# Edge scatter stage: the rank mask of the VectorE same-bucket count is served from PSUM instead of SBUF

A Trainium2 kernel in raw Bass, reviewed for correctness before it was run.

## The reference

~~~python
import numpy as np
import jax
import jax.numpy as jnp
def _softmax(x, axis=-1):
    return jax.nn.softmax(x, axis=axis)
def _gelu(x):
    return jax.nn.gelu(x, approximate=True)
def _silu(x):
    return jax.nn.silu(x)
def _sigmoid(x):
    return jax.nn.sigmoid(x)
def _layernorm(x, axis=-1, eps=1e-05):
    m = jnp.mean(x, axis=axis, keepdims=True)
    v = jnp.var(x, axis=axis, keepdims=True)
    return (x - m) / jnp.sqrt(v + eps)
def _scatter_add(tgt, idx, src, axis=0):
    return tgt.at[idx].add(src)
def _segment_sum(src, seg, n):
    return jax.ops.segment_sum(src, seg, n)
kernel_name = 'mk_gnn_resnorm_d4_gnn_r8_8fa63c'
def setup_inputs(seed: int=0):
    np.random.seed(seed)
    _w = jnp.asarray
    def _rec_inputs():
        import jax
        import jax.numpy as jnp
        _gk = jax.random.key(seed)
        x = -0.000202 + 1 * jax.random.normal(jax.random.fold_in(_gk, 1), (6250, 128), jnp.float32)
        _s = jax.random.randint(jax.random.fold_in(_gk, 2), (50000,), 0, 6250, jnp.int32)
        _d = jax.random.randint(jax.random.fold_in(_gk, 3), (50000,), 0, 6250, jnp.int32)
        _loop = jnp.arange(6250, dtype=jnp.int32)
        src = jnp.concatenate([_s, _d, _loop])
        dst = jnp.concatenate([_d, _s, _loop])
        _o = jnp.argsort(dst, stable=True)
        src = src[_o]
        dst = dst[_o]
        edge_attr_128 = -4.21973e-05 + 0.999841 * jax.random.normal(jax.random.fold_in(_gk, 11), (106250, 128), jnp.float32)
        edge_attr_16 = -1.02531e-05 + 0.999808 * jax.random.normal(jax.random.fold_in(_gk, 12), (106250, 16), jnp.float32)
        edge_attr_64 = 7.68618e-05 + 1.00005 * jax.random.normal(jax.random.fold_in(_gk, 13), (106250, 64), jnp.float32)
        return (x, src, dst, edge_attr_128, edge_attr_16, edge_attr_64)
    x, src, dst, edge_attr_128, edge_attr_16, edge_attr_64 = _rec_inputs()
    def _L0_gnn_setup():
        import jax, jax.numpy as jnp
        import numpy as np
        N, E, D, L = (6250, 75000, 128, 4)
        BN_EPS = 1e-05
        LN_EPS = 1e-05
        def _bn(h, g, b):
            m = h.mean(axis=0)
            v = h.var(axis=0)
            return (h - m) * jax.lax.rsqrt(v + BN_EPS) * g + b
        def _ln(h, g, b):
            m = h.mean(axis=-1, keepdims=True)
            v = h.var(axis=-1, keepdims=True)
            return (h - m) * jax.lax.rsqrt(v + LN_EPS) * g + b
        key = jax.random.key(seed)
        ks = jax.random.split(key, 8)
        s = 0.08
        return {'x': jax.random.normal(ks[0], (N, D), dtype=jnp.float32), 'edge_index': jax.random.randint(ks[1], (2, E), 0, N, dtype=jnp.int64), 'eps': jnp.zeros((L,), jnp.float32), 'W1': jax.random.normal(ks[2], (L, D, D), dtype=jnp.float32) * s, 'b1': jnp.zeros((L, D), jnp.float32), 'bn1_g': jnp.ones((L, D), jnp.float32), 'bn1_b': jnp.zeros((L, D), jnp.float32), 'W2': jax.random.normal(ks[3], (L, D, D), dtype=jnp.float32) * s, 'b2': jnp.zeros((L, D), jnp.float32), 'bn2_g': jnp.ones((L, D), jnp.float32), 'bn2_b': jnp.zeros((L, D), jnp.float32), 'obn_g': jnp.ones((L, D), jnp.float32), 'obn_b': jnp.zeros((L, D), jnp.float32), 'ln_g': jnp.ones((D,), jnp.float32), 'ln_b': jnp.zeros((D,), jnp.float32), 'fp_W1': jax.random.normal(ks[4], (D, 2 * D), dtype=jnp.float32) * s, 'fp_b1': jnp.zeros((2 * D,), jnp.float32), 'fp_ln1_g': jnp.ones((2 * D,), jnp.float32), 'fp_ln1_b': jnp.zeros((2 * D,), jnp.float32), 'fp_W2': jax.random.normal(ks[5], (2 * D, D), dtype=jnp.float32) * s, 'fp_b2': jnp.zeros((D,), jnp.float32), 'fp_ln2_g': jnp.ones((D,), jnp.float32), 'fp_ln2_b': jnp.zeros((D,), jnp.float32)}
    _L0_gnn_all = _L0_gnn_setup()
    _L0_gnn_in = {k: v for k, v in _L0_gnn_all.items() if k in ('eps', 'W1', 'b1', 'bn1_g', 'bn1_b', 'W2', 'b2', 'bn2_g', 'bn2_b', 'obn_g', 'obn_b', 'ln_g', 'ln_b', 'fp_W1', 'fp_b1', 'fp_ln1_g', 'fp_ln1_b', 'fp_W2', 'fp_b2', 'fp_ln2_g', 'fp_ln2_b')}
    del _L0_gnn_all
    def _L1_gnn_setup():
        import jax, jax.numpy as jnp
        import numpy as np
        N_NODES = 12500
        N_EDGES = 125000
        IN_CH = 128
        OUT_CH = 128
        T_DIM = 64
        key = jax.random.key(seed)
        ks = jax.random.split(key, 9)
        x = jax.random.normal(ks[0], (N_NODES, IN_CH), dtype=jnp.float32)
        edge_index = jax.random.randint(ks[1], (2, N_EDGES), 0, N_NODES, dtype=jnp.int64)
        temporal_features = jax.random.normal(ks[2], (N_EDGES, T_DIM), dtype=jnp.float32)
        s = 1.0 / np.sqrt(IN_CH)
        st = 1.0 / np.sqrt(T_DIM)
        W_S_w = jax.random.uniform(ks[3], (OUT_CH, IN_CH), minval=-s, maxval=s, dtype=jnp.float32)
        W_S_b = jax.random.uniform(ks[4], (OUT_CH,), minval=-s, maxval=s, dtype=jnp.float32)
        W_T_w = jax.random.uniform(ks[5], (OUT_CH, IN_CH), minval=-s, maxval=s, dtype=jnp.float32)
        W_T_b = jax.random.uniform(ks[6], (OUT_CH,), minval=-s, maxval=s, dtype=jnp.float32)
        T_w = jax.random.uniform(ks[7], (OUT_CH, T_DIM), minval=-st, maxval=st, dtype=jnp.float32)
        T_b = jax.random.uniform(ks[8], (OUT_CH,), minval=-st, maxval=st, dtype=jnp.float32)
        return {'x': x, 'edge_index': edge_index, 'temporal_features': temporal_features, 'W_S_w': W_S_w, 'W_S_b': W_S_b, 'W_T_w': W_T_w, 'W_T_b': W_T_b, 'T_w': T_w, 'T_b': T_b}
    _L1_gnn_all = _L1_gnn_setup()
    _L1_gnn_in = {k: v for k, v in _L1_gnn_all.items() if k in ('W_S_w', 'W_S_b', 'W_T_w', 'W_T_b', 'T_w', 'T_b')}
    del _L1_gnn_all
    def _L2_gnn_setup():
        import jax, jax.numpy as jnp
        import numpy as np
        N, E, C, EC, L = (6250, 75000, 128, 16, 4)
        LN_EPS = 1e-05
        key = jax.random.key(seed)
        ks = jax.random.split(key, 10)
        return {'x': jax.random.normal(ks[0], (N, C), jnp.float32), 'edge_attr': jax.random.normal(ks[1], (E, EC), jnp.float32), 'We': jax.random.normal(ks[2], (EC, C), jnp.float32) / np.sqrt(EC).astype(np.float32), 'be': jnp.zeros((C,), jnp.float32), 'W1': jax.random.normal(ks[3], (L, C, C), jnp.float32) / np.sqrt(C).astype(np.float32), 'b1': jnp.zeros((L, C), jnp.float32), 'W2': jax.random.normal(ks[4], (L, C, C), jnp.float32) / np.sqrt(C).astype(np.float32), 'b2': jnp.zeros((L, C), jnp.float32), 'gamma': jnp.ones((L, C), jnp.float32), 'beta': jnp.zeros((L, C), jnp.float32), 'edge_index': jax.random.randint(ks[5], (2, E), 0, N, dtype=jnp.int32)}
    _L2_gnn_all = _L2_gnn_setup()
    _L2_gnn_in = {k: v for k, v in _L2_gnn_all.items() if k in ('We', 'be', 'W1', 'b1', 'W2', 'b2', 'gamma', 'beta')}
    del _L2_gnn_all
    def _L3_gnn_setup():
        import jax, jax.numpy as jnp
        import numpy as np
        NUM_HEADS = 8
        BN_EPS = 1e-05
        ATTN_EPS = 1e-06
        key = jax.random.key(seed)
        N, E, D = (6250, 75000, 128)
        ks = jax.random.split(key, 7)
        s = 1.0 / np.sqrt(D).astype(np.float32)
        return {'x': jax.random.normal(ks[0], (N, D), jnp.float32), 'edge_attr': jax.random.normal(ks[1], (E, D), jnp.float32), 'WQ': jax.random.normal(ks[2], (D, D), jnp.float32) * s, 'WK': jax.random.normal(ks[3], (D, D), jnp.float32) * s, 'WV': jax.random.normal(ks[4], (D, D), jnp.float32) * s, 'WE': jax.random.normal(ks[5], (D, D), jnp.float32) * s, 'bn_gamma': jnp.ones((D,), jnp.float32), 'bn_beta': jnp.zeros((D,), jnp.float32), 'edge_index': jax.random.randint(ks[6], (2, E), 0, N, dtype=jnp.int32)}
    _L3_gnn_all = _L3_gnn_setup()
    _L3_gnn_in = {k: v for k, v in _L3_gnn_all.items() if k in ('WQ', 'WK', 'WV', 'WE', 'bn_gamma', 'bn_beta')}
    del _L3_gnn_all
    return {'x': x, 'src': src, 'dst': dst, 'edge_attr_128': edge_attr_128, 'edge_attr_16': edge_attr_16, 'edge_attr_64': edge_attr_64, 'L0_gnn_eps': _L0_gnn_in['eps'], 'L0_gnn_W1': _L0_gnn_in['W1'], 'L0_gnn_b1': _L0_gnn_in['b1'], 'L0_gnn_bn1_g': _L0_gnn_in['bn1_g'], 'L0_gnn_bn1_b': _L0_gnn_in['bn1_b'], 'L0_gnn_W2': _L0_gnn_in['W2'], 'L0_gnn_b2': _L0_gnn_in['b2'], 'L0_gnn_bn2_g': _L0_gnn_in['bn2_g'], 'L0_gnn_bn2_b': _L0_gnn_in['bn2_b'], 'L0_gnn_obn_g': _L0_gnn_in['obn_g'], 'L0_gnn_obn_b': _L0_gnn_in['obn_b'], 'L0_gnn_ln_g': _L0_gnn_in['ln_g'], 'L0_gnn_ln_b': _L0_gnn_in['ln_b'], 'L0_gnn_fp_W1': _L0_gnn_in['fp_W1'], 'L0_gnn_fp_b1': _L0_gnn_in['fp_b1'], 'L0_gnn_fp_ln1_g': _L0_gnn_in['fp_ln1_g'], 'L0_gnn_fp_ln1_b': _L0_gnn_in['fp_ln1_b'], 'L0_gnn_fp_W2': _L0_gnn_in['fp_W2'], 'L0_gnn_fp_b2': _L0_gnn_in['fp_b2'], 'L0_gnn_fp_ln2_g': _L0_gnn_in['fp_ln2_g'], 'L0_gnn_fp_ln2_b': _L0_gnn_in['fp_ln2_b'], 'L1_gnn_W_S_w': _L1_gnn_in['W_S_w'], 'L1_gnn_W_S_b': _L1_gnn_in['W_S_b'], 'L1_gnn_W_T_w': _L1_gnn_in['W_T_w'], 'L1_gnn_W_T_b': _L1_gnn_in['W_T_b'], 'L1_gnn_T_w': _L1_gnn_in['T_w'], 'L1_gnn_T_b': _L1_gnn_in['T_b'], 'L2_gnn_We': _L2_gnn_in['We'], 'L2_gnn_be': _L2_gnn_in['be'], 'L2_gnn_W1': _L2_gnn_in['W1'], 'L2_gnn_b1': _L2_gnn_in['b1'], 'L2_gnn_W2': _L2_gnn_in['W2'], 'L2_gnn_b2': _L2_gnn_in['b2'], 'L2_gnn_gamma': _L2_gnn_in['gamma'], 'L2_gnn_beta': _L2_gnn_in['beta'], 'L3_gnn_WQ': _L3_gnn_in['WQ'], 'L3_gnn_WK': _L3_gnn_in['WK'], 'L3_gnn_WV': _L3_gnn_in['WV'], 'L3_gnn_WE': _L3_gnn_in['WE'], 'L3_gnn_bn_gamma': _L3_gnn_in['bn_gamma'], 'L3_gnn_bn_beta': _L3_gnn_in['bn_beta']}
def reference(x, src, dst, edge_attr_128, edge_attr_16, edge_attr_64, L0_gnn_eps, L0_gnn_W1, L0_gnn_b1, L0_gnn_bn1_g, L0_gnn_bn1_b, L0_gnn_W2, L0_gnn_b2, L0_gnn_bn2_g, L0_gnn_bn2_b, L0_gnn_obn_g, L0_gnn_obn_b, L0_gnn_ln_g, L0_gnn_ln_b, L0_gnn_fp_W1, L0_gnn_fp_b1, L0_gnn_fp_ln1_g, L0_gnn_fp_ln1_b, L0_gnn_fp_W2, L0_gnn_fp_b2, L0_gnn_fp_ln2_g, L0_gnn_fp_ln2_b, L1_gnn_W_S_w, L1_gnn_W_S_b, L1_gnn_W_T_w, L1_gnn_W_T_b, L1_gnn_T_w, L1_gnn_T_b, L2_gnn_We, L2_gnn_be, L2_gnn_W1, L2_gnn_b1, L2_gnn_W2, L2_gnn_b2, L2_gnn_gamma, L2_gnn_beta, L3_gnn_WQ, L3_gnn_WK, L3_gnn_WV, L3_gnn_WE, L3_gnn_bn_gamma, L3_gnn_bn_beta):
    import jax
    import jax.numpy as jnp
    def _L0_gnn_ref(x, edge_index, eps, W1, b1, bn1_g, bn1_b, W2, b2, bn2_g, bn2_b, obn_g, obn_b, ln_g, ln_b, fp_W1, fp_b1, fp_ln1_g, fp_ln1_b, fp_W2, fp_b2, fp_ln2_g, fp_ln2_b):
        import jax, jax.numpy as jnp
        import numpy as np
        N, E, D, L = (6250, 75000, 128, 4)
        BN_EPS = 1e-05
        LN_EPS = 1e-05
        def _bn(h, g, b):
            m = h.mean(axis=0)
            v = h.var(axis=0)
            return (h - m) * jax.lax.rsqrt(v + BN_EPS) * g + b
        def _ln(h, g, b):
            m = h.mean(axis=-1, keepdims=True)
            v = h.var(axis=-1, keepdims=True)
            return (h - m) * jax.lax.rsqrt(v + LN_EPS) * g + b
        src, dst = (edge_index[0], edge_index[1])
        for i in range(L):
            x_in = x
            agg = jax.ops.segment_sum(x[src], dst, num_segments=N)
            h = (1.0 + eps[i]) * x + agg
            h = jax.nn.relu(_bn(h @ W1[i] + b1[i], bn1_g[i], bn1_b[i]))
            h = _bn(h @ W2[i] + b2[i], bn2_g[i], bn2_b[i])
            if i < L - 1:
                h = jax.nn.relu(h)
            h = _bn(h, obn_g[i], obn_b[i])
            if i < L - 1:
                h = jax.nn.relu(h)
            x = h + x_in
        x = _ln(x, ln_g, ln_b)
        h = jax.nn.relu(_ln(x @ fp_W1 + fp_b1, fp_ln1_g, fp_ln1_b))
        h = jax.nn.relu(_ln(h @ fp_W2 + fp_b2, fp_ln2_g, fp_ln2_b))
        return h
    def _L1_gnn_ref(x, edge_index, temporal_features, W_S_w, W_S_b, W_T_w, W_T_b, T_w, T_b):
        import jax, jax.numpy as jnp
        import numpy as np
        N_NODES = 12500
        N_EDGES = 125000
        IN_CH = 128
        OUT_CH = 128
        T_DIM = 64
        num_nodes = x.shape[0]
        row, col = (edge_index[0], edge_index[1])
        self_features = x @ W_S_w.T + W_S_b
        neighbor_features = x[col] @ W_T_w.T + W_T_b
        temporal_encodings = temporal_features @ T_w.T + T_b
        messages = neighbor_features + temporal_encodings
        aggregated = jax.ops.segment_sum(messages, row, num_segments=num_nodes)
        return jax.nn.relu(self_features + aggregated)
    def _L2_gnn_ref(x, edge_attr, We, be, W1, b1, W2, b2, gamma, beta, edge_index):
        import jax, jax.numpy as jnp
        import numpy as np
        N, E, C, EC, L = (6250, 75000, 128, 16, 4)
        LN_EPS = 1e-05
        src = edge_index[0]
        dst = edge_index[1]
        ea = jax.nn.silu(edge_attr @ We + be)
        n = x.shape[0]
        for l in range(L):
            msg = jax.nn.relu(x[src] + ea)
            agg = jax.ops.segment_sum(msg, dst, num_segments=n)
            h = x + agg
            h = jax.nn.silu(h @ W1[l] + b1[l]) @ W2[l] + b2[l]
            y = x + h
            mu = y.mean(-1, keepdims=True)
            var = y.var(-1, keepdims=True)
            x = (y - mu) * jax.lax.rsqrt(var + LN_EPS) * gamma[l] + beta[l]
        return x
    def _L3_gnn_ref(x, edge_attr, WQ, WK, WV, WE, bn_gamma, bn_beta, edge_index):
        import jax, jax.numpy as jnp
        import numpy as np
        NUM_HEADS = 8
        BN_EPS = 1e-05
        ATTN_EPS = 1e-06
        N, D = x.shape
        H = NUM_HEADS
        dh = D // H
        Q = (x @ WQ).reshape(N, H, dh)
        K = (x @ WK).reshape(N, H, dh)
        V = (x @ WV).reshape(N, H, dh)
        Eh = (edge_attr @ WE).reshape(-1, H, dh)
        src, dst = (edge_index[0], edge_index[1])
        score = K[src] * Q[dst] / jnp.sqrt(jnp.float32(dh)) * Eh
        score = jnp.exp(jnp.clip(score.sum(-1, keepdims=True), -5.0, 5.0))
        msg = V[src] * score
        wV = jax.ops.segment_sum(msg, dst, num_segments=N)
        Z = jax.ops.segment_sum(score, dst, num_segments=N)
        h_attn = (wV / (Z + ATTN_EPS)).reshape(N, D)
        h = x + h_attn
        mean = h.mean(axis=0)
        var = jnp.mean((h - mean) ** 2, axis=0)
        return (h - mean) * jax.lax.rsqrt(var + BN_EPS) * bn_gamma + bn_beta
    edge_index = jnp.stack([src, dst])
    x = _layernorm(x + _L0_gnn_ref(x, edge_index, L0_gnn_eps, L0_gnn_W1, L0_gnn_b1, L0_gnn_bn1_g, L0_gnn_bn1_b, L0_gnn_W2, L0_gnn_b2, L0_gnn_bn2_g, L0_gnn_bn2_b, L0_gnn_obn_g, L0_gnn_obn_b, L0_gnn_ln_g, L0_gnn_ln_b, L0_gnn_fp_W1, L0_gnn_fp_b1, L0_gnn_fp_ln1_g, L0_gnn_fp_ln1_b, L0_gnn_fp_W2, L0_gnn_fp_b2, L0_gnn_fp_ln2_g, L0_gnn_fp_ln2_b), axis=-1)
    x = _layernorm(x + _L1_gnn_ref(x, edge_index, edge_attr_64, L1_gnn_W_S_w, L1_gnn_W_S_b, L1_gnn_W_T_w, L1_gnn_W_T_b, L1_gnn_T_w, L1_gnn_T_b), axis=-1)
    x = _layernorm(x + _L2_gnn_ref(x, edge_attr_16, L2_gnn_We, L2_gnn_be, L2_gnn_W1, L2_gnn_b1, L2_gnn_W2, L2_gnn_b2, L2_gnn_gamma, L2_gnn_beta, edge_index), axis=-1)
    x = _layernorm(x + _L3_gnn_ref(x, edge_attr_128, L3_gnn_WQ, L3_gnn_WK, L3_gnn_WV, L3_gnn_WE, L3_gnn_bn_gamma, L3_gnn_bn_beta, edge_index), axis=-1)
    return x
_drawn_inputs = setup_inputs
def setup_inputs(seed=0):
    import zlib
    import numpy as np
    out = dict(_drawn_inputs(seed))
    spreads = {'L0_gnn_eps': (0.0, 0.676),
     'L0_gnn_b1': (0.0, 0.8),
     'L0_gnn_bn1_g': (1.0, 0.2),
     'L0_gnn_bn1_b': (0.0, 0.1),
     'L0_gnn_b2': (0.0, 0.8),
     'L0_gnn_bn2_g': (1.0, 0.6),
     'L0_gnn_bn2_b': (0.0, 0.328),
     'L0_gnn_obn_g': (1.0, 0.2),
     'L0_gnn_obn_b': (0.0, 0.1),
     'L0_gnn_ln_g': (1.0, 0.2),
     'L0_gnn_ln_b': (0.0, 0.1),
     'L0_gnn_fp_b1': (0.0, 0.1),
     'L0_gnn_fp_ln1_g': (1.0, 0.2),
     'L0_gnn_fp_ln1_b': (0.0, 0.1),
     'L0_gnn_fp_b2': (0.0, 0.1),
     'L0_gnn_fp_ln2_g': (1.0, 0.2),
     'L0_gnn_fp_ln2_b': (0.0, 0.1),
     'L2_gnn_be': (0.0, 0.1),
     'L2_gnn_b1': (0.0, 0.8),
     'L2_gnn_b2': (0.0, 0.8),
     'L2_gnn_gamma': (1.0, 0.2),
     'L2_gnn_beta': (0.0, 0.1),
     'L3_gnn_bn_gamma': (1.0, 0.2),
     'L3_gnn_bn_beta': (0.0, 0.1)}
    factors = {'L1_gnn_W_S_b': 6.334}
    for name, (base, spread) in spreads.items():
        noise = np.random.default_rng([zlib.crc32(name.encode()), seed]).standard_normal(out[name].shape)
        drawn = base * np.exp(spread * noise) if base else spread * noise
        out[name] = jnp.asarray(drawn.astype(out[name].dtype))
    for name, factor in factors.items():
        out[name] = (out[name] * factor).astype(out[name].dtype)
    return out
~~~

## The kernel before

This version passed the check below.

Parts that the change does not touch are left out, as marked.

~~~python
from contextlib import ExitStack
import numpy as np
import concourse.bass as bass
from concourse import mybir
F32, I32, U8, U16 = mybir.dt.float32, mybir.dt.int32, mybir.dt.uint8, mybir.dt.uint16
BF16 = mybir.dt.bfloat16
ALU, ACT = mybir.AluOpType, mybir.ActivationFunctionType
PE_E, DVE_E, SP_E = mybir.EngineType.PE, mybir.EngineType.DVE, mybir.EngineType.SP
ds = bass.ds
N, E, D = 6250, 106250, 128
P = 128
LAYERS = 4
HEADS = 8
DH = D // HEADS
A16, A64 = 16, 64
A16_4 = 4 * (A16 + 1)
EPS = 1e-5
ATTN_EPS = 1e-6
TILES = -(-N // P)
PER = 4
RING = 4
COLS = -(-E // (P * PER * RING)) * PER * RING
E_PAD = COLS * P
LOADS = COLS // PER // RING
NT = 125
NTILES = N // NT
BKT = NTILES + 1
NODES_PAD = BKT * P
UNIT = 4
GSLOTS = P * UNIT
GROUPS = ((E + (UNIT - 1) * NTILES * NTILES) // UNIT + NTILES * (P - 1)) // P + 1
Q = 8
COPIES = 16
TRIPS = -(-GROUPS // (2 * Q)) * 2
GROUPS = TRIPS * Q
UNITS = GROUPS * P
SLOTS = UNITS * UNIT
SURE = E // GSLOTS
GCOLS = -(-GROUPS // P)
HB = 8
PIECES = 8
PGROUPS = GROUPS // PIECES
ATRIPS = GROUPS // RING
assert E_PAD - E <= GSLOTS and GROUPS % PIECES == 0 and GROUPS % RING == 0 and TILES * P // NT == NTILES
MAGIC = 12582912.0
FIFTHS = 5
FIFTH_W = NTILES // FIFTHS * D
EARLY = NTILES * (D - NT)
assert N <= NODES_PAD - EARLY
BLK = 2 * NT
NBLK = N // BLK
SLOTS_PS = 5
SWEEPS = NBLK // SLOTS_PS
AX = A64 + 2
REC = 328
AT_EH, AT_EA, AT_A64, AT_META = 0, D, 2 * D, 2 * D + AX
MSG_W = UNIT * D
XT, HT, AC, NA, RE = range(5)
SUMS_W = D + HEADS
# ... lines 60 to 78 left out
W_AT, W_N = weight_columns()
R_AT, R_N = row_columns()
C_AT, C_N = feature_columns()
# ... lines 82 to 140 left out
            self.n += 1
        else:
            self.k += 1
    def wait(self):
        self.eng.wait_ge(self.sem, self.n if self.base is None else self.base + self.k)
    def link(self, ins):
        self.mark(ins)
        self.wait()
    def trip(self, i, per):
        self.base, self.k = self.n + i * per, 0
    def leave(self, trips, per):
        assert self.k == per, (self.k, per)
        self.n, self.base = self.n + trips * per, None
def program(nc, A):
    ctx = ExitStack()
    with ctx:
        def sb(name, shape, dt=F32):
            return ctx.enter_context(nc.sbuf_tensor(name, shape, dt))
        def sem(name):
            return ctx.enter_context(nc.semaphore(name))
        def sems(name, n=RING):
            return [sem(f"{name}{k}") for k in range(n)]
        rec = nc.dram_tensor("rec", [SLOTS + GSLOTS, REC], F32).ap()
        pair_s = nc.dram_tensor("pair_s", [2 * UNITS, 2], I32).ap()
        node_row = {w: nc.dram_tensor(f"node_row_{w}", [UNITS], I32) for w in "ds"}
        msg_units = nc.dram_tensor("msg_units", [UNITS + P, MSG_W], F32).ap()
        tile_row = nc.dram_tensor("tile_row", [5, GCOLS, P], I32).ap()
        key_row = nc.dram_tensor("key_row", [E_PAD], U16).ap()
        dst_tile_row = nc.dram_tensor("dst_tile_row", [E_PAD], U8).ap()
        ea_units = nc.dram_tensor("ea_units", [UNITS, MSG_W], F32).ap()
        table = {"out": A["out"], "kv": nc.dram_tensor("kv_table", [N, 2 * D], F32).ap()}
        rec_units = rec.rearrange("(u j) w -> u (j w)", j=UNIT)
        rec_gpj = rec[0:SLOTS, :].rearrange("(g p j) w -> p g j w", p=P, j=UNIT)
        node_bytes = {w: node_row[w].bitcast(U8).ap() for w in "ds"}
        big = sb("big", [P, 5 * NODES_PAD])
        weights = sb("weights", [P, W_N])
        rows = sb("rows", [P, R_N])
        feats = sb("feats", [P, C_N])
        attr_w = sb("attr_w", [AX, D])
        node = {w: sb(f"node_{w}", [P, GROUPS * UNIT], U8) for w in "ds"}
        unit_at = {w: sb(f"unit_at_{w}", [P, GROUPS], I32) for w in "ds"}
        src_at = sb("src_at", [P, GROUPS * UNIT], I32)
        tile_at = sb("tile_at", [1, 5, GROUPS], I32)
        last_at = sb("last_at", [1, BKT], I32)
        gath = sb("gath", [P, Q, MSG_W])
        onehot = sb("onehot", [P, RING, GSLOTS])
        row_b = sb("row_b", [P, 2 * Q // RING, RING * GSLOTS], U8)
        idx_ring = sb("idx_ring", [P, RING, PER], I32)
        heads = sb("heads", [P, RING, PER * HEADS])
        iota = sb("iota", [P, P])
        part = sb("part", [P, 1])
        one = sb("one", [P, 1])
        ident = sb("ident", [P, P])
        stats = sb("stats", [P, NTILES * 6])
        st3 = stats[0:NT, :].rearrange("p (t s) -> p t s", s=6)
        mv = sb("mv", [P, NTILES * 3])
        mv3 = mv[:, :].rearrange("p (t s) -> p t s", s=3)
        scale = sb("scale", [P, NTILES])
        shift = sb("shift", [P, NTILES])
        eps1 = sb("eps1", [P, LAYERS])
        ps = ctx.enter_context(nc.psum_tensor("ps", [P, 8, 512], F32))
        def T(b, n=N, rows_=P):
            return big[0:rows_, b * NODES_PAD:b * NODES_PAD + n]
        def nat(b, w=D):
            return big[0:NT, b * NODES_PAD:b * NODES_PAD + NTILES * w].rearrange("p (t w) -> p t w", w=w)
        def weight(name, off=0, width=D):
            return weights[:, W_AT[name] + off:W_AT[name] + off + width]
        def row(name, width=D):
            name, l = name if isinstance(name, tuple) else (name, 0)
            at = R_AT[name] + l * D
            return rows[0:NT, at:at + width]
        def feat(name):
            return feats[:, C_AT[name]:C_AT[name] + 1]
        at = [0]
        def part_of_big(shape, start=None):
            if start is not None:
                at[0] = start
            n = int(np.prod(shape[1:]))
            v = big[0:shape[0], at[0]:at[0] + n]
            at[0] += n
            assert at[0] <= 5 * NODES_PAD
            if len(shape) == 5:
                v = v.rearrange("p (a b c d) -> p a b c d", a=shape[1], b=shape[2], c=shape[3])
            elif len(shape) == 4:
                v = v.rearrange("p (a b c) -> p a b c", a=shape[1], b=shape[2])
            elif len(shape) == 3:
                v = v.rearrange("p (a b) -> p a b", a=shape[1])
            return v
        meta_e = part_of_big([P, COLS, 3], HT * NODES_PAD).bitcast(I32)
        tiles_of_e = part_of_big([P, 2, COLS])
        tile_f = {w: tiles_of_e[:, k, :] for k, w in enumerate("ds")}
        oh_e = part_of_big([P, RING * PER * BKT]).bitcast(BF16)\
            .rearrange("p (r t k b) -> p r t k b", r=RING, t=2, k=PER)
        prod = part_of_big([P, PER, 2, BKT])
        look = part_of_big([P, PER, 2])
        rank_e = part_of_big([P, PER])
        unit_i = part_of_big([P, PER]).bitcast(I32)
        same = part_of_big([P, PER, PER * P])
        earlier = part_of_big([P, PER * P])
        lower = earlier[:, (PER - 1) * P:]
        before = part_of_big([P, P])
        ones = part_of_big([P, P])
        tab = part_of_big([BKT, 2, 2 * BKT])
        turned_e = part_of_big([BKT, 2, PER * P])
        tile_b = part_of_big([BKT, RING, PER * P // 4]).bitcast(U8)
        key_b = part_of_big([P, RING, PER * P // 2]).bitcast(U16)
        a16_w = part_of_big([A16_4, PER, D])
        assert at[0] <= NA * NODES_PAD
        blank = part_of_big([P, UNIT, REC], RE * NODES_PAD)
        attr_t = part_of_big([P, RING, PER * P])
        a16_t = gath[0:A16_4, 0:RING, 0:P]
        key_i = {w: part_of_big([P, COLS]).bitcast(I32) for w in "ds"}
        key_f = part_of_big([P, COLS])
        assert at[0] <= 5 * NODES_PAD
        rec_r = part_of_big([P, RING, PER, REC], XT * NODES_PAD)
        bucket = part_of_big([P, COLS])
        assert at[0] <= HT * NODES_PAD
        small = gath[:, 4:8, :].rearrange("p a b -> p (a b)")
        sm_at = [0]
        def of_small(shape):
            n = int(np.prod(shape[1:]))
            v = small[0:shape[0], sm_at[0]:sm_at[0] + n]
            sm_at[0] += n
            assert sm_at[0] <= 4 * MSG_W
            return v if len(shape) == 2 else v.rearrange("p (a b) -> p a b", a=shape[1])
        hist_u, hist_in, pre = (of_small([BKT, 2, BKT]) for _ in range(3))
        base_u = of_small([BKT, 2, BKT])
        quad, some, blank_f = (of_small([BKT, BKT]) for _ in range(3))
        groups_of = of_small([BKT, 2])
        start_of = of_small([BKT, 2])
        groups_b = of_small([BKT, 2, P])
        starts_row = of_small([P, 2, BKT])
        le = of_small([P, BKT])
        col_part = of_small([P, GCOLS])
        tiles_f = of_small([P, 2, GCOLS])
        last_f = of_small([1, BKT])
        trash_at = of_small([P, 1])
        blank_at = sb("blank_at", [BKT, BKT], I32)
        tiles_i = sb("tiles_i", [P, 5, GCOLS], I32)
        oh_h = onehot[:, :, :].rearrange("p a b -> p (a b)")[:, 0:2 * 2 * HB * BKT]\
            .rearrange("p (r t k b) -> p r t k b", r=2, t=2, k=HB)
        keys_t = gath[:, 0, 0:P].bitcast(U16).rearrange("p (b e) -> p b e", b=2)
        dst_tiles_t = gath[:, 0, P:P + P // 2].bitcast(U8).rearrange("p (b e) -> p b e", b=2)
        src_v = gath[:, 1:3, :].rearrange("p a b -> p (a b)")[:, 0:COLS].bitcast(I32)
        meta_in = part_of_big([P, GROUPS, UNIT, 4], HT * NODES_PAD).bitcast(I32)
        pair = part_of_big([P, GROUPS, 2], AC * NODES_PAD).bitcast(I32)
        group_at = part_of_big([P, GROUPS]).bitcast(I32)
        pair_to = part_of_big([P, GROUPS]).bitcast(I32)
        pair_blank = row_b[:, 0:2, :].rearrange("p a b -> p (a b)")[:, 0:GROUPS * 8].bitcast(I32)\
            .rearrange("p (g w) -> p g w", w=2)
        att_re = part_of_big([P, Q // 2, UNIT * REC], RE * NODES_PAD)
        att_gath = gath[:, :, :].rearrange("p r f -> p (r f)")[:, 0:(Q // 2 - 1) * UNIT * REC]\
            .rearrange("p (r w) -> p r w", w=UNIT * REC)
        assert UNIT * REC <= R_AT["v_b2"]
        def att_slot(q):
            if q < Q // 2:
                return att_re[:, q, :]
            return att_gath[:, q - Q // 2, :] if q < Q - 1 else rows[:, 0:UNIT * REC]
        ea_r = part_of_big([P, Q, MSG_W], HT * NODES_PAD)
        assert at[0] <= NA * NODES_PAD
        upper = big[:, :].bitcast(BF16).rearrange("p (n t) -> p n t", t=2)[:, :, 1]
        REST, LOW = HT * NODES_PAD - EARLY, AC * NODES_PAD - EARLY
        hots_t = onehot[:, :, :].bitcast(BF16)[:, :, 0:GSLOTS]
        kv_r = part_of_big([P, RING, PER, 2 * D], NA * NODES_PAD)
        eh_r = part_of_big([P, RING, PER, D])
        node_f = weights[:, 0:GROUPS * UNIT]
        oht_r = weights[:, GROUPS * UNIT:GROUPS * UNIT + 2 * GSLOTS].rearrange("p (r k e) -> p r k e", r=2, k=PER)
        assert GROUPS * UNIT + 2 * GSLOTS <= W_AT["ws"]
        vs_r = gath[:, :, :].rearrange("p r f -> p (r f)")[:, 0:RING * PER * SUMS_W]\
            .rearrange("p (r k f) -> p r k f", r=RING, k=PER)
        assert RING * PER * SUMS_W <= 6 * MSG_W
        sums_at = big[0:NT, HT * NODES_PAD:HT * NODES_PAD + NTILES * SUMS_W].rearrange("p (t f) -> p t f", f=SUMS_W)
        hots = onehot[:, :, 0:UNIT * NT].rearrange("p r (k e) -> p r k e", e=NT)
        ea_kept = sem("ea_kept")
        stage_done = sem("stage_done")
        keys_in, vals_in, loaded = sem("keys_in"), sem("vals_in"), sem("loaded")
        consts, pool_step = sem("consts"), sem("pool_step")
        dve_chain, score_chain = sem("dve_chain"), sem("score_chain")
        blank_made, zeroed, tail_blank = sem("blank_made"), sem("zeroed"), sem("tail_blank")
        keys_made, keys_turned, keys_kept, keys_out = sem("keys_made"), sem("keys_turned"), sem("keys_kept"), sems("keys_out", 2)
        hist_hot, hist_read = sem("hist_hot"), sem("hist_read")
        table_step, table_sums = sem("table_step"), sem("table_sums")
        rows_made, rows_moved = sem("rows_made"), sem("rows_moved")
        last_blank, unit_blank = sem("last_blank"), sem("unit_blank")
        pair_hot, turned, ranked = (sem(k) for k in ("pair_hot", "turned", "ranked"))
        run_ready, tab_kept, look_ready, looked = (sem(k) for k in ("run_ready", "tab_kept", "look_ready", "looked"))
        placed, rec_mm, rec_ready = sem("placed"), sem("rec_mm"), sem("rec_ready")
        att_in, att2_in, key_in, rec_out = sems("att_in"), sems("att2_in"), sems("key_in"), sems("rec_out")
        tile_in = sems("tile_in")
        meta_loaded = sems("meta_loaded", PIECES)
        pair_made, pair_out, rows_out, src_in = sem("pair_made"), sem("pair_out"), sem("rows_out"), sem("src_in")
        pair_in, words_made = sem("pair_in"), sem("words_made")
        stored, gathered, ea_in = (sems(k, Q) for k in ("stored", "gathered", "ea_in"))
        row_in = sems("row_in", 2 * Q // RING)
        row_hot, rows_mm, evicted = sem("row_hot"), sem("rows_mm"), sem("evicted")
        row_spread = sem("row_spread")
        rest_made, low_cut = sem("rest_made"), sem("low_cut")
        onehot_ready, seg_done, seg_added = sem("onehot_ready"), sem("seg_done"), sem("seg_added")
        msg_sum, msg_ready = sem("msg_sum"), sem("msg_ready")
        distances = sem("distances")
        attn_ready, score_ready, exp_done = sem("attn_ready"), sem("score_ready"), sem("exp_done")
# ... lines 342 to 395 left out
        HIDDEN_PS = 8 - SLOTS_PS
# ... lines 397 to 403 left out
        SUM_D, SUM_S, NAT_D, NAT_S, ATT_D = range(5)
        own = {"sum": ("s", NAT_S, "d", SUM_D), "msg": ("s", NAT_S, "d", SUM_D), "attr": ("d", NAT_D, "s", NAT_S)}
        PASSES = ("sum",) * LAYERS + ("attr",) + ("msg",) * LAYERS
# ... lines 407 to 538 left out
        def _(pool):
            def setup(n):
# ... lines 541 to 545 left out
                pool.memset(before, 1.0).then_inc(pool_step, 1)
                pool.memset(earlier, 1.0).then_inc(pool_step, 1)
                pool.memset(ones, 1.0).then_inc(consts, 1)
                pool.wait_ge(pool_step, 3)
# ... lines 550 to 612 left out
        def _(pe):
            run = ps[0:BKT, 2, 0:BKT]
            def buckets(n):
                pe.wait_ge(keys_made, 1)
                for b in range(-(-COLS // P)):
                    w = min(P, COLS - b * P)
                    if b >= 2:
                        pe.wait_ge(keys_kept, b - 1)
                    pe.transpose(ps[0:w, 1 + b % 2, 0:P], bucket[:, b * P:b * P + w], ident[:, :])
                    pe.transpose(ps[0:w, 1 + b % 2, P:2 * P], tile_f["d"][:, b * P:b * P + w], ident[:, :])\
                      .then_inc(keys_turned, 1)
# ... lines 624 to 834 left out
        def _(act):
# ... lines 836 to 976 left out
            FIFTH = NTILES // 5
            MOST, REST = slice(0, NT // 16 * 16), slice(NT // 16 * 16, NT)
# ... lines 979 to 1044 left out
                for i in range(5):
                    act.wait_ge(mm_free, n["blocks"] * NBLK + SLOTS_PS * (i + 1))
                    for p in MOST, REST:
                        act.dma_start(table[tab][i * FIFTH * NT:(i + 1) * FIFTH * NT, :].rearrange("(t p) w -> p t w", p=NT)[p],
                                      nat(dst, w)[p, i * FIFTH:(i + 1) * FIFTH, :]).then_inc(io_done, 16)
                act.wait_ge(io_done, 2 * 16 * (n["io"] + 5))
                act.nop(nofuse=True).then_inc(stage_done, 1)
            def load_x(n, b):
                act.wait_ge(io_done, 2 * 16 * (n["io"] + 1))
                act.nop(nofuse=True).then_inc(stage_done, 1)
            walk(act, buckets=buckets, scatter=scatter, edges=edges, attn=attn, linear=linear, to_nat=to_nat, to_t=to_t,
                 norm_apply=norm_apply, norm_linear=norm_linear, norm_out=norm_out, layer_norm=layer_norm,
                 attend=attend, conv=conv, linear_nat=linear_nat, load_x=load_x)
        @block.vector
        def _(dve):
            ch, sch = Chain(dve, dve_chain), Chain(dve, score_chain)
            def setup(n):
                dve.wait_ge(consts, 6)
                ch.mark(dve.memset(blank, 0.0))
                ch.link(dve.memset(a16_w, 0.0))
                dve.memset(one[:, :], 1.0)
                dve.memset(rec_r[:, :, :, AT_A64 + A64:AT_META], 1.0)
                dve.memset(rec_r[:, :, :, AT_META + 4:REC], 0.0)
                dve.memset(big[0:NT, NA * NODES_PAD + NTILES * D:(NA + 1) * NODES_PAD], 0.0)
                dve.memset(row_b[:, :, :].rearrange("p a b -> p (a b)")[:, GROUPS * 8:].bitcast(I32), 0)
                dve.memset(pair_blank[:, :, 0], -1)
                dve.memset(pair_blank[:, :, 1], UNITS)
                ch.link(dve.tensor_scalar(trash_at, part[:, :], float(UNITS), None, ALU.add))
                dve.memset(blank[:, :, AT_META + 1:AT_META + 3].bitcast(I32), 255)
                dve.tensor_copy(blank[:, :, AT_META + 3].bitcast(I32), trash_at.to_broadcast([P, UNIT])).then_inc(blank_made, 1)
                dve.nop(nofuse=True).then_inc(stage_done, 1)
            def buckets(n):
                dve.wait_ge(keys_in, 32)
                for w in "ds":
                    t = tile_f[w]
                    ch.link(dve.tensor_copy(key_f, key_i[w]))
                    ch.link(dve.tensor_scalar(t, key_f, 1.0 / NT, -0.5 * (NT - 1) / NT, ALU.mult, ALU.add))
                    ch.link(dve.tensor_scalar(t, t, MAGIC, None, ALU.add))
                    ch.link(dve.tensor_scalar(t, t, -MAGIC, None, ALU.add))
                    ch.link(dve.scalar_tensor_tensor(meta_e[:, :, 2 if w == "d" else 1], t, -float(NT), key_f,
                                                     ALU.mult, ALU.add))
                dve.scalar_tensor_tensor(bucket, tile_f["d"], 64.0, tile_f["s"], ALU.mult, ALU.add).then_inc(keys_made, 1)
                def trip(i, first):
                    for r in range(2):
                        if not first:
                            dve.wait_ge(hist_read, 2 * i + r - 1)
                        for k, w in enumerate("ds"):
                            last = dve.tensor_tensor(
                                oh_h[:, r, k, :, :], iota[:, 0:BKT].unsqueeze(1).to_broadcast([P, HB, BKT]),
                                tile_f[w][:, ds((2 * i + r) * HB, HB)].unsqueeze(2).to_broadcast([P, HB, BKT]), ALU.is_equal)
                        last.then_inc(hist_hot, 1)
                rolled(dve, COLS // HB // 2, trip)
                dve.wait_ge(hist_read, COLS // HB)
                u = hist_u[:, 0, :]
                ch.link(dve.tensor_scalar(u, ps[0:BKT, 0, 0:BKT], 1.0 / UNIT, 0.5 * (UNIT - 1) / UNIT, ALU.mult, ALU.add))
                ch.link(dve.tensor_scalar(u, u, MAGIC, None, ALU.add))
                dve.tensor_scalar(u, u, -MAGIC, None, ALU.add).then_inc(table_step, 1)
                dve.wait_ge(table_sums, 1)
                ch.link(dve.tensor_copy(hist_u[:, 1, :], ps[0:BKT, 3, 0:BKT]))
                for w in range(2):
                    ch.link(dve.tensor_tensor_scan(hist_in[:, w, :], ones[0:BKT, 0:BKT], hist_u[:, w, :], 0.0,
                                                   ALU.mult, ALU.add))
                ch.mark(dve.tensor_tensor(pre[:, :, :], hist_in[:, :, :], hist_u[:, :, :], ALU.subtract))
                ch.link(dve.tensor_scalar(groups_of[:, :], hist_in[:, :, BKT - 1], 1.0 / P, 0.5 * (P - 1) / P,
                                          ALU.mult, ALU.add))
                ch.link(dve.tensor_scalar(groups_of[:, :], groups_of[:, :], MAGIC, None, ALU.add))
                ch.link(dve.tensor_scalar(groups_of[:, :], groups_of[:, :], -MAGIC, None, ALU.add))
                for w in range(2):
                    last = dve.tensor_scalar(groups_b[:, w, :], ones[0:BKT, :], groups_of[:, w:w + 1], None, ALU.mult)
                last.then_inc(table_step, 1)
                dve.wait_ge(table_sums, 2)
                ch.link(dve.tensor_scalar(start_of[:, :], ps[0:BKT, 5, 0:2], float(P), None, ALU.mult))
                for w in range(2):
                    ch.link(dve.tensor_scalar(base_u[:, w, :], pre[:, w, :], start_of[:, w:w + 1], None, ALU.add))
                dve.tensor_scalar(quad[:, :], base_u[:, 0, :], float(UNIT), None, ALU.mult).then_inc(table_step, 1)
                ch.link(dve.tensor_copy(starts_row[:, :, :], ps[:, 4, 0:128].rearrange("p (w b) -> p w b", b=64)[:, :, 0:BKT]))
                for c in range(GCOLS):
                    ch.link(dve.tensor_scalar(col_part[:, c:c + 1], part[:, :], float(c * P), None, ALU.add))
                    for w in range(2):
                        ch.link(dve.tensor_scalar(le[:, :], starts_row[:, w, :], col_part[:, c:c + 1], 0.0, ALU.is_le,
                                                  ALU.add, accum_out=tiles_f[:, w, c:c + 1]))
                dve.tensor_scalar(tiles_i[:, 0:2, :], tiles_f[:, :, :], -1.0, float(NT), ALU.add, ALU.mult)
                dve.tensor_scalar(tiles_i[:, 2:4, :], tiles_f[:, :, :], -1.0, float(D), ALU.add, ALU.mult)
                ch.mark(dve.tensor_scalar(tiles_i[:, 4, :], tiles_f[:, 0, :], -1.0, float(SUMS_W), ALU.add, ALU.mult))
                ch.link(dve.tensor_tensor(last_f[:, :], starts_row[0:1, 0, :], ps[0:1, 4, 128:128 + BKT], ALU.add))
                ch.link(dve.tensor_scalar(last_f[:, :], last_f[:, :], -1.0, 0.0, ALU.add, ALU.max))
                dve.tensor_scalar(last_at[:, :], last_f[:, :], float(P), None, ALU.mult).then_inc(rows_made, 1)
                tr = trash_at[0:BKT, 0:1]
                ch.mark(dve.tensor_scalar(some[:, :], hist_u[:, 0, :], 1.0, None, ALU.min))
                ch.link(dve.scalar_tensor_tensor(blank_f[:, :], hist_u[:, 0, :], -1.0, base_u[:, 0, :], ALU.add, ALU.add))
                ch.link(dve.tensor_scalar(blank_f[:, :], blank_f[:, :], tr, None, ALU.subtract))
                ch.link(dve.tensor_tensor(blank_f[:, :], blank_f[:, :], some[:, :], ALU.mult))
                ch.mark(dve.tensor_scalar(blank_at[:, :], blank_f[:, :], tr, None, ALU.add))
                dve.wait_ge(table_sums, 3)
                for k in range(2):
                    last = dve.tensor_tensor(tab[:, k, BKT:2 * BKT], ps[0:BKT, 6, 0:BKT], base_u[:, 0, :], ALU.subtract)
                ch.link(last)
                dve.wait_ge(vals_in, 16)
                dve.tensor_copy(meta_e[:, :, 0], src_v).then_inc(stage_done, 1)
            def scatter(n):
                dve.wait_ge(loaded, 16 * (5 + PER))
                ch.link(dve.tensor_scalar(eps1[:, :], rows[:, R_AT["eps"]:R_AT["eps"] + LAYERS], 1.0, None, ALU.add))
                def hot(g, q, fresh):
                    if not fresh:
                        dve.wait_ge(run_ready, g - RING + 2)
                    dve.tensor_tensor(oh_e[:, q, :, :, :],
                                      iota[:, 0:BKT].unsqueeze(1).unsqueeze(1).to_broadcast([P, 2, PER, BKT]),
                                      tiles_of_e[:, :, ds(g * PER, PER)].unsqueeze(3).to_broadcast([P, 2, PER, BKT]),
                                      ALU.is_equal).then_inc(pair_hot, 1)
                def turn(g, q, trip, fresh):
                    dve.wait_ge(tile_in[q], 16 * (trip + 1))
                    if not fresh:
                        dve.wait_ge(look_ready, g - 1)
                    dve.tensor_scalar(turned_e[:, q % 2, :], tile_b[:, q, :], part[0:BKT, 0:1], None, ALU.is_equal)\
                       .then_inc(turned, 1)
                def lap(i, first, last_lap):
                    ch.trip(i, 4 * RING)
                    for q in range(RING):
                        g = i * RING + q
                        if first and q == 0:
                            hot(0, 0, True)
                            hot(1, 1, True)
                            turn(0, 0, 0, True)
                        if not (last_lap and q >= RING - 2):
                            hot(g + 2, (q + 2) % RING, first and q < 2)
                        if not (last_lap and q == RING - 1):
                            turn(g + 1, (q + 1) % RING, i + (q + 1) // RING, first and q == 0)
                        dve.wait_ge(key_in[q], 16 * (i + 1))
                        for k in range(PER):
                            last = dve.scalar_tensor_tensor(same[:, k, 0:(k + 1) * P], key_b[:, q, 0:(k + 1) * P],
                                                            bucket[:, ds(g * PER + k, 1)], earlier[:, (PER - 1 - k) * P:],
                                                            ALU.is_equal, ALU.mult, accum_out=rank_e[:, k:k + 1])
                        last.then_inc(ranked, 1)
                        dve.wait_ge(look_ready, g + 1)
                        dve.tensor_tensor(prod, ps[:, 3 * (q % 2), 0:PER * 2 * BKT].rearrange("p (k t b) -> p k t b", k=PER, t=2),
                                          oh_e[:, q, 1, :, :].unsqueeze(2).to_broadcast([P, PER, 2, BKT]), ALU.mult)\
                           .then_inc(looked, 1)
                        dve.wait_ge(looked, g + 1)
                        ch.link(dve.tensor_reduce(look.rearrange("p k t -> p (k t)"), prod.rearrange("p k t b -> p (k t) b"),
                                                  mybir.AxisListType.X, ALU.add))
                        dve.wait_ge(ranked, g + 1)
                        if not first:
                            dve.wait_ge(rec_out[q], 16 * PER * i)
                        ch.link(dve.tensor_tensor(idx_ring[:, q, :], look[:, :, 0], rank_e[:, :], ALU.add))
                        ch.link(dve.tensor_single_scalar(unit_i[:, :], idx_ring[:, q, :], 2, ALU.arith_shift_right))
                        ch.mark(dve.tensor_tensor(rec_r[:, q, :, AT_META + 3].bitcast(I32), unit_i[:, :], look[:, :, 1], ALU.add))
                        ch.wait()
                        dve.nop(nofuse=True).then_inc(placed, 1)
                laps(dve, LOADS, lap)
                ch.leave(LOADS, 4 * RING)
            def metadata(n):
                pair_b = pair.rearrange("p g w -> p (g w)").bitcast(U8).rearrange("p (g w) -> p g w", w=8)
                for k in range(PIECES):
                    g = slice(k * PGROUPS, (k + 1) * PGROUPS)
                    s = slice(k * PGROUPS * UNIT, (k + 1) * PGROUPS * UNIT)
                    dve.wait_ge(meta_loaded[k], 16 * UNIT)
                    ch.link(dve.tensor_copy(unit_at["d"][:, g], meta_in[:, g, 0, 3]))
                    if k == 0:
                        dve.wait_ge(pool_step, 5)
                    ch.link(dve.scalar_tensor_tensor(pair_to[:, g], unit_at["d"][:, g], float(UNITS), group_at[:, g],
                                                     ALU.is_ge, ALU.mult))
                    ch.mark(dve.tensor_tensor(pair_to[:, g], pair_to[:, g], unit_at["d"][:, g], ALU.add))
                    dve.tensor_copy(pair_b[:, g, 0:UNIT], meta_in[:, g, :, 1])
                    dve.tensor_copy(node["d"][:, s].rearrange("p (g j) -> p g j", j=UNIT), meta_in[:, g, :, 2])
                    dve.tensor_copy(src_at[:, s].rearrange("p (g j) -> p g j", j=UNIT), meta_in[:, g, :, 0])\
                       .then_inc(pair_made, 1)
                dve.wait_ge(pair_in, 16)
                dve.tensor_copy(group_at.bitcast(U8).rearrange("p (g w) -> p g w", w=UNIT), pair_b[:, :, 0:UNIT])\
                   .then_inc(words_made, 1)
            def edges(n, way, l):
                _, _, w, sum_row = own[way]
                base, laps_before = n["edges"] * GROUPS, n["edges"] * TRIPS
                SETS = 2 * Q // RING
                def row_here(i, k):
                    dve.wait_ge(row_in[k], 16 * (n["edges"] * (TRIPS // 2) + i + 1))
                def spread(k):
                    words = row_b[:, k, :].bitcast(I32)
                    dve.stream_shuffle(words, words, [0] * 32).then_inc(row_spread, 1)
                def row_hots(i, first, last):
                    for h in range(2):
                        for q in range(Q):
                            k = (h * Q + q) // RING
                            if q % RING == 0:
                                dve.wait_ge(row_spread, n["edges"] * (GROUPS // RING) + i * SETS + k + 1)
                            g, r = i * (2 * Q) + h * Q + q, q % RING
                            if not (first and h == 0 and q < RING):
                                dve.wait_ge(rows_mm, base + g - RING + 1)
                            more = q % RING == 1 and not (last and k == SETS - 1)
                            if more:
                                row_here(i + (k + 1) // SETS, (k + 1) % SETS)
                            dve.tensor_scalar(hots_t[0:NT, r, :].rearrange("p (j u) -> p j u", u=P),
                                              row_b[0:NT, k, q % RING * GSLOTS:(q % RING + 1) * GSLOTS]
                                              .rearrange("p (u j) -> p j u", j=UNIT), part[0:NT, 0:1], None,
                                              ALU.is_equal).then_inc(row_hot, 1)
                            if more:
                                spread((k + 1) % SETS)
                if n["edges"] == 0:
                    for b in (REST, LOW):
                        dve.memset(big[0:NT, b + NTILES * D:b + BKT * D], 0.0)
                    for k in range(FIFTHS):
                        cut(dve, NA, k)
                row_here(0, 0)
                spread(0)
                laps(dve, TRIPS // 2, row_hots)
                dve.wait_ge(rows_mm, base + GROUPS)
                if way == "sum":
                    dve.tensor_scalar(T(AC), T(XT), eps1[:, l:l + 1], None, ALU.mult)
                elif way == "msg":
                    dve.tensor_copy(T(AC), T(XT))
                else:
                    dve.memset(T(AC), 0.0)
                    dve.memset(T(HT, NODES_PAD), 0.0)
                ch.link(dve.memset(T(AC, NODES_PAD)[:, N:], 0.0))
                def one_hots(g, r, fresh):
                    if not fresh:
                        dve.wait_ge(seg_done, base + g - RING + 1)
                    dve.tensor_tensor(hots[:, r, :, :], iota[:, 0:NT].unsqueeze(1).to_broadcast([P, UNIT, NT]),
                                      node[w][:, ds(g * UNIT, UNIT)].unsqueeze(2).to_broadcast([P, UNIT, NT]),
                                      ALU.is_equal).then_inc(onehot_ready, 1)
                def message(i, q):
                    dve.wait_ge(gathered[q], 16 * (laps_before + i + 1))
                    dve.wait_ge(ea_in[q], 16 * (n["edges", way] * TRIPS + i + 1))
                    dve.tensor_tensor(gath[:, q, :], gath[:, q, :], ea_r[:, q, :], ALU.add).then_inc(msg_sum, 1)
                def add(g, r, at_, first):
                    dve.wait_ge(seg_done, base + g + 1)
                    if not first:
                        dve.wait_ge(seg_added, base + g)
                    if way == "attr":
                        a, z = (big[0:NT, ds(at_ + b * NODES_PAD, w_)] for b, w_ in ((AC, D), (HT, AX)))
                        dve.tensor_tensor(a, a, ps[0:NT, RING + r, 0:D], ALU.add)
                        ins = dve.tensor_tensor(z, z, ps[0:NT, RING + r, D:D + AX], ALU.add)
# ... lines 1276 to 1534 left out
def kernel(**inputs):
# ... lines 1536 to 1578 left out
    A = {k: nc.dram_tensor(f"in_{k}", v.shape, mybir.dt.from_np(v.dtype), kind="ExternalInput").ap()
         for k, v in arrays.items()}
    A["out"] = nc.dram_tensor("out", (N, D), F32, kind="ExternalOutput").ap()
# ... lines 1582 to 1585 left out
~~~

## The change

The scatter stage ranks each edge among the edges of its bucket with `scalar_tensor_tensor` calls that compare `key_b` with `bucket` and multiply by the mask `earlier`. The change copies the 512-column mask once into PSUM bank 1 when the stage begins, and the ranking calls read it from there. Each call then has one tensor input from SBUF and one from PSUM, so it should no longer take the second SBUF read interface that VectorE shares with GpSimd. The mask values and the rank arithmetic stay the same.

~~~diff
--- before.py
+++ after.py
@@ -237,8 +237,9 @@
         unit_i = part_of_big([P, PER]).bitcast(I32)
         same = part_of_big([P, PER, PER * P])
         earlier = part_of_big([P, PER * P])
         lower = earlier[:, (PER - 1) * P:]
+        earlier_ps = ps[:, 1, :]
         before = part_of_big([P, P])
         ones = part_of_big([P, P])
         tab = part_of_big([BKT, 2, 2 * BKT])
         turned_e = part_of_big([BKT, 2, PER * P])
@@ -1141,8 +1142,9 @@
                 ch.link(last)
                 dve.wait_ge(vals_in, 16)
                 dve.tensor_copy(meta_e[:, :, 0], src_v).then_inc(stage_done, 1)
             def scatter(n):
+                ch.link(dve.tensor_copy(earlier_ps, earlier))
                 dve.wait_ge(loaded, 16 * (5 + PER))
                 ch.link(dve.tensor_scalar(eps1[:, :], rows[:, R_AT["eps"]:R_AT["eps"] + LAYERS], 1.0, None, ALU.add))
                 def hot(g, q, fresh):
                     if not fresh:
@@ -1171,9 +1173,9 @@
                             turn(g + 1, (q + 1) % RING, i + (q + 1) // RING, first and q == 0)
                         dve.wait_ge(key_in[q], 16 * (i + 1))
                         for k in range(PER):
                             last = dve.scalar_tensor_tensor(same[:, k, 0:(k + 1) * P], key_b[:, q, 0:(k + 1) * P],
-                                                            bucket[:, ds(g * PER + k, 1)], earlier[:, (PER - 1 - k) * P:],
+                                                            bucket[:, ds(g * PER + k, 1)], earlier_ps[:, (PER - 1 - k) * P:],
                                                             ALU.is_equal, ALU.mult, accum_out=rank_e[:, k:k + 1])
                         last.then_inc(ranked, 1)
                         dve.wait_ge(look_ready, g + 1)
                         dve.tensor_tensor(prod, ps[:, 3 * (q % 2), 0:PER * 2 * BKT].rearrange("p (k t b) -> p k t b", k=PER, t=2),
~~~

## The check

The check is the build for the chip, then a run in the instruction-level simulator with its race detector on. The run must end, and the outputs must be finite and agree with the reference within bounds. The ways it can end:

A. it passes
B. a data race: two accesses to the same memory (SBUF, PSUM or DRAM) that nothing orders, a PSUM bank conflict among them
C. a semaphore race: a wait that different increments can meet, or an increment or clear that is not ordered with a wait and can change what the wait sees
D. deadlock or hang: instructions wait on each other for ever, whether the build finds the cycle, the simulator stops, or the run times out
E. NaN or inf turns up in an output or on the way
F. wrong values: finite, but they differ from the reference by more than the check allows
G. a read of memory that was never written or still holds another tile's data, or an access out of bounds
H. the build refuses the kernel: no space, an operand or instruction that the hardware rules do not allow, or a check of the builder such as low-precision accumulation
I. the chip stops the program with an error

## The review, before the run

**Shape and space.** `earlier` is `[P, PER * P]`, 128 × 512 fp32. `ps[:, 1, :]` is 512 fp32, exactly one 2 KiB bank. The slices `earlier_ps[:, (PER - 1 - k) * P:]` are `(k + 1) * P` wide, matching `same` and `key_b`. Safe.

**Operand rules.** The Trainium skill's PSUM page allows at most one tensor input from PSUM per VectorE instruction and 4-byte writes only. `key_b` and the pointer scalar `bucket` are in SBUF, only the mask is in PSUM, and the copy is fp32. All operands start at partition 0. Safe.

**Mask ready before the copy.** Pool writes `earlier`. VectorE passes `dve.wait_ge(consts, 6)` in `setup`, and the old reads relied on the same wait. Six fits iota, part, ident, ones, before and the triangular part of `earlier`, although most of those increments are not shown. The copy runs earlier than the old first read, but still after that wait.

**Copy before its reads.** `ch.link(...)` marks the copy and waits for it, so the later VectorE reads are ordered. The extra link raises `self.n` once, before `ch.trip(i, 4 * RING)` takes its base. Each `q` still makes four chain increments, so `ch.leave(LOADS, 4 * RING)` holds at 16.

**Bank 1 during scatter.** The lookup uses `3 * (q % 2)`, banks 0 and 3. `run` is in bank 2. The record products need 512 columns for Eh and 512 for the 16-wide attributes. Two buffers of those take four banks, most naturally 4 to 7, which leaves bank 1 free. The PE scatter body is not shown. `turned_e` is now built by VectorE from `tile_b`, so no transpose there needs a bank.

**Bank 1 left over from `buckets`.** This place deserves the least trust. COLS is 52 × 16 = 832, so there are 7 transpose batches. Bank 1 takes b = 0, 2, 4, 6. VectorE does not evacuate them and GpSimd cannot read PSUM, so ScalarE does, raising `keys_kept`.

PE's wait `keys_kept >= b - 1` reaches only 5 at b = 6, so it covers the evacuations of b = 0 to 4. The new copy needs the evacuation of b = 6 as well. The first visible VectorE wait that could imply it is `tile_in`, after the copy.

Earlier edges can close this. VectorE leaves `buckets` only after `table_sums` reaches 3, which orders it after PE's transposes. `run` is defined ahead of PE's `buckets`, and `quad` looks like its seed. Seeding bank 2 there requires PE to wait for batch b = 5's evacuation, most naturally by waiting for all seven. If that wait precedes the third `table_sums` increment, the copy is ordered after ScalarE's last read. A stage barrier that includes ScalarE would do the same. If PE waits for only 6, or waits after that increment, bank 1 has an unordered read and write.

**After scatter.** Later stages may overwrite bank 1. VectorE's mask reads precede the `placed` increments, and the existing bank 0 and 3 reads already need the same stage ordering. No VectorE access to bank 1 in `scatter` follows the last lap.

**Accumulation bits.** VectorE writes do not change them, and no matmul should accumulate into bank 1 during scatter. Later groups must already open with their own start flag.

**Numerics and hangs.** The mask holds zeros and ones, copied exactly in fp32, so ranks are identical. No new semaphore is added. The one new wait is for an instruction already issued and cannot block.

The inferred early drain of the transposes and the likely free bank favour a pass. The main doubt is ScalarE's last bank 1 evacuation.

A 0.64, B 0.24, C 0.01, D 0.01, E 0.01, F 0.04, G 0.02, H 0.02, I 0.01

Forecast: A

## The result

The version failed with a data race.

~~~text
PsumBankConflict: PSUM bank conflict (core 0): DVE WRITE(ps) and the earlier Activation READ(ps) both use PSUM bank 1, partitions 0-31, and nothing orders them: the earlier instruction is Activation instruction #26 and engine DVE is only synchronized with Activation instructions through #18. Two engines may not access one 2048-byte PSUM bank within the same 32-partition quadrant at the same time, reads included and whether or not their bytes overlap (here partitions 0-63 on Activation and 0-127 on DVE): the bank is one single-ported RAM per partition and the hardware does not arbitrate. On trn2 the NEFF runs to completion and NRT reports TRAINIUM_NC_ERROR_TYPE_PSUM_COLLISION (NRT_EXEC_COMPLETED_WITH_ERR, code 1004), a colliding read can return corrupted data and a colliding Activation or DVE write is mostly dropped; measured for every pairing of a PE write, an Activation read or write and a DVE read or write in one block, clean across quadrants and across banks. Order the two with a semaphore wait, or put them on different banks. (neuron-cc's scheduler fences such pairs, in a pass concourse does not run; Tile serializes the accesses to each PSUM bank.)
Prior Instruction I-34126 : ACT Activation out=[dt.uint8@gath_set+512:[[16384, 64], [1, 128]]] in=[dt.float32@ps_set+640:[[4096, 64], [1, 128]], 0, 1, 0] func=ActivationFunctionType.Copy  update:S[keys_kept]++1
Current Instruction I-41337 : DVE TensorCopy wait:S[stage_done]>=2 out=[dt.float32@ps_set+512:[[4096, 128], [1, 512]]] in=[dt.float32@big_set+13976:[[32640, 128], [1, 512]]]  update:S[dve_chain]++1
~~~

## The repair

A later version passed the same check. Against the failing version:

~~~diff
--- before.py
+++ after.py
@@ -1137,18 +1137,19 @@
                 ch.link(dve.tensor_tensor(blank_f[:, :], blank_f[:, :], some[:, :], ALU.mult))
                 ch.mark(dve.tensor_scalar(blank_at[:, :], blank_f[:, :], tr, None, ALU.add))
                 dve.wait_ge(table_sums, 3)
                 for k in range(2):
                     last = dve.tensor_tensor(tab[:, k, BKT:2 * BKT], ps[0:BKT, 6, 0:BKT], base_u[:, 0, :], ALU.subtract)
                 ch.link(last)
                 dve.wait_ge(vals_in, 16)
                 dve.tensor_copy(meta_e[:, :, 0], src_v).then_inc(stage_done, 1)
             def scatter(n):
+                dve.wait_ge(keys_kept, -(-COLS // P))
                 ch.link(dve.tensor_copy(earlier_ps, earlier))
                 dve.wait_ge(loaded, 16 * (5 + PER))
                 ch.link(dve.tensor_scalar(eps1[:, :], rows[:, R_AT["eps"]:R_AT["eps"] + LAYERS], 1.0, None, ALU.add))
                 def hot(g, q, fresh):
                     if not fresh:
                         dve.wait_ge(run_ready, g - RING + 2)
                     dve.tensor_tensor(oh_e[:, q, :, :, :],
                                       iota[:, 0:BKT].unsqueeze(1).unsqueeze(1).to_broadcast([P, 2, PER, BKT]),
                                       tiles_of_e[:, :, ds(g * PER, PER)].unsqueeze(3).to_broadcast([P, 2, PER, BKT]),
~~~

## Why

**The fault.** `dve.tensor_copy(earlier_ps, earlier)` at the top of `scatter` makes VectorE write the whole of PSUM bank 1. In the stage before, `buckets`, that bank belongs to PE and ScalarE. PE transposes into `ps[0:w, 1 + b % 2, ...]`, ScalarE copies the results out, and `keys_kept` counts those copies. Nothing makes VectorE wait for the last of them.

**Which read it is.** COLS is 832, so `range(-(-COLS // P))` gives seven batches, b = 0 to 6, and bank 1 takes b = 0, 2, 4 and 6. The last batch has w = 832 − 768 = 64 columns, so its transposes fill 64 partitions.

The tool's prior instruction reads `ps_set+640:[[4096, 64], [1, 128]]`. Bank 1 starts at element 512, so this is columns 128 to 255 on 64 partitions: the dst-tile half of b = 6. Its update `keys_kept` is the seventh. The copy writes `ps_set+512`, 512 columns on 128 partitions, so the two share bytes as well as a bank.

**Why no earlier edge covers it.** At b = 6 PE executes `pe.wait_ge(keys_kept, b - 1)`, a wait for 5, which vouches for the evacuations of b = 0 to 4. VectorE then waits for `table_sums` up to 3. If PE raises it, as the sums read from PSUM suggest, it can tell VectorE about ScalarE only what PE itself had waited for.

The tool says VectorE is synchronized with ScalarE through #18, and the racing read is #26. If ScalarE issues four instructions per batch, #18 is the evacuation of b = 4, exactly what PE's wait for 5 gives. ScalarE's lines are left out, so that reading is an inference.

The stage gate does not help. The tool shows the copy carrying `wait:S[stage_done]>=2`. Two increments are visible up to there: the nop that ends `setup` and `dve.tensor_copy(meta_e[:, :, 0], src_v).then_inc(stage_done, 1)`, which ends `buckets`. Both come from VectorE, so they add nothing about ScalarE beyond what VectorE had already waited for. The `tile_in` and `key_in` waits come after the copy.

Before the change, no printed VectorE line touches bank 1 in these two stages. The old read of `earlier` from SBUF needed no such edge.

**The repair.** The only added line is `dve.wait_ge(keys_kept, -(-COLS // P))`, placed before the copy. The value is ceil(832 / 128) = 7, and the seventh increment is attached to the very read the tool named. VectorE therefore starts its write only when the last ScalarE read of bank 1 in `buckets` has completed.

This is a real ordering edge, so it cures the fault rather than silencing the check. It cannot hang: the transposes wait for `keys_made`, which VectorE raises earlier in `buckets`, and the repaired run passed.

The alias `earlier_ps`, the copy and the changed mask operand stay as they were. That run shows bank 1 is free for the mask through `scatter`, so neither the operand form nor the bank choice was at fault.

**Not settled.** The evidence does not show how far apart in time the read and the write fell. It also does not show whether the move to PSUM gains any speed.

## On a chip

It could do harm on a chip: the skill's page "PSUM — Partial Sum Buffer" says that two engines on one bank and quadrant at once raise a collision error (status 1004), with wrong data for colliding reads and most of a colliding VectorE write lost. Here that could corrupt the stored dst tiles. The same page reports that a write colliding only with a read landed intact, so the rank mask itself would likely survive. The harm needs the write to overlap or precede the read, and the long histogram loop between the transposes and the copy makes that look unlikely; no timing is shown.

## The review in hindsight

The review named the exact cause and the exact read but chose A. It counted seven batches, gave bank 1 to b = 0, 2, 4 and 6, saw that PE's wait reaches only 5, and wrote that the copy "needs the evacuation of b = 6 as well".

The step that went wrong is "Earlier edges can close this". It then took an edge no printed line contains: "Seeding bank 2 there requires PE to wait for batch b = 5's evacuation, most naturally by waiting for all seven." Even the wait that bank 2 needs is for 6, one short of the last bank 1 read.

The second hope, "A stage barrier that includes ScalarE would do the same", could be weighed from printed lines. The increments of `stage_done` in `setup` and `buckets` that are shown are VectorE's own, `buckets` ending in `dve.tensor_copy(meta_e[:, :, 0], src_v).then_inc(stage_done, 1)`. A gate met by the waiting engine's own increments orders nothing on ScalarE.

The missing PE, ScalarE and stage-walk lines are not the review's fault. With the printed lines giving an edge to 5 and a need for 7, B deserved more than 0.24. Its checks of operand rules, shape, chain counts and the freedom of bank 1 during `scatter` held in the repaired run.

## What to carry to other kernels

When a change gives a PSUM bank to an engine that did not use it before, find the last access by every earlier engine and name the wait that covers it. A ring wait such as `b - 1` leaves the last batches uncovered, so the new user needs an edge that covers the last batch in that bank. A stage counter says nothing about an engine that neither raises it nor was waited for, directly or through other engines, by one that does; check who increments it. An edge that merely seems natural in unseen code is not an edge.
